# A change to a kernel

A Trainium2 kernel in raw Bass. Each change is traced through the code before it is run; then its result is given, and at the end why.

## The inputs

The reference program's inputs, by name, type and shape:

~~~text
x: float32 [32, 64, 256]
ctx_1024: float32 [32, 1601, 256]
mask_BxSxS2_bk0: bool [32, 64, 1601]
L0_xattn_Wq: float32 [256, 256]
L0_xattn_Wk: float32 [256, 256]
L0_xattn_Wv: float32 [256, 256]
L0_attn_in_proj_w: float32 [1024, 256]
L0_attn_conv_w: float32 [512, 4]
L0_attn_conv_b: float32 [512]
L0_attn_x_proj_w: float32 [33, 512]
L0_attn_A_log: float32 [512, 16]
L0_attn_D_param: float32 [512]
L0_attn_dt_w: float32 [512, 1]
L0_attn_dt_b: float32 [512]
L0_attn_out_w: float32 [256, 512]
L0_attn_ln_g: float32 [512]
L0_attn_ln_b: float32 [512]
L0_ffn_gate_weight: float32 [8, 256]
L0_ffn_shared_gate_up: float32 [1876, 256]
L0_ffn_shared_down: float32 [256, 938]
L0_ffn_experts_gate_up: float32 [8, 1876, 256]
L0_ffn_experts_down: float32 [8, 256, 938]
~~~

## The kernel

This version passes the check below. Parts that the changes do not touch are left out, as marked.

~~~python
from contextlib import ExitStack
import numpy as np
import concourse.bass as bass
from concourse import mybir
F32 = mybir.dt.float32
BF16 = mybir.dt.bfloat16
F16 = mybir.dt.float16
U8 = mybir.dt.uint8
U32 = mybir.dt.uint32
ALU = mybir.AluOpType
ACT = mybir.ActivationFunctionType
AX = mybir.AxisListType
P = 128
BATCH, SEQ, DIM = 32, 64, 256
TOKENS = BATCH * SEQ
TILES = TOKENS // P
HALVES = DIM // P
CTX = 1601
KROWS = CTX // P
KREST = CTX - KROWS * P
KT = KROWS + 1
INNER, STATE, TAPS = 512, 16, 4
Q = INNER // P
CHUNK = 512
CHUNKS = TOKENS // CHUNK
CB = CHUNK // SEQ
PADDED = SEQ + TAPS - 1
EXPERTS, TOPK, FF = 8, 2, 938
FP = 118
FG = 8
SLOTS = 256
SLOT_TILES = TOKENS * TOPK // SLOTS + EXPERTS - 1
# ... lines 33 to 36 left out
        self.sem, self.n = sem, 0
# ... lines 38 to 41 left out
def build(nc, x, ctx_rows, mask_t, wq, wk, wv_t, in_w_t, conv_w, conv_b, bc_w_t, dt_row_t, a_log,
# ... lines 43 to 46 left out
    def sem(name):
        stage_sems.append(nc.alloc_semaphore(name=name))
        return stage_sems[-1]
# ... lines 50 to 53 left out
    def sb(stack, name, shape, dt=F32):
        return stack.enter_context(nc.sbuf_tensor(name, shape, dt))
    with keep:
        xres = sb(keep, "xres", [P, TILES, DIM])
        xnT = sb(keep, "xnT", [P, HALVES, TOKENS])
        ident = sb(keep, "ident", [P, P])
# ... lines 60 to 63 left out
        banks = [keep.enter_context(nc.psum_tensor(f"bank{i}", [P, 512], F32)) for i in range(8)]
        ten_rows = [None]
        xs_rows = nc.dram_tensor("xs_rows", (SLOT_TILES * SLOTS, DIM), F32, kind="Internal").ap()
        ys_rows = nc.dram_tensor("ys_rows", (SLOT_TILES * SLOTS, DIM), F32, kind="Internal").ap()
        def layernorm(tag, stack, before=None):
            xn = sb(stack, f"xn_{tag}", [P, TILES, DIM])
# ... lines 70 to 72 left out
            xn_ready, turned, bank_free = sem(f"xn_ready_{tag}"), sem(f"turned_{tag}"), sem(f"turn_free_{tag}")
            def vector(dve):
                for i in range(TILES):
                    if before:
                        before(dve, i)
                    dve.bn_stats(stats[:, i, :], xres[:, i, :]).then_inc(stats_done, 1)
# ... lines 79 to 82 left out
                dve.reciprocal(rstd[:, :], rstd[:, :]).then_inc(rstd_done, 1)
                dve.wait_ge(rstd_done, 1)
                for i in range(TILES):
                    dve.tensor_scalar(xn[:, i, :], xres[:, i, :], meanvar[:, i, 0:1], rstd[:, i:i + 1],
                                      ALU.subtract, ALU.mult).then_inc(xn_ready, 1)
            def scalar(act):
                act.wait_ge(aggr_done, TILES)
                act.activation(rstd[:, :], meanvar[:, :, 1], ACT.Sqrt, bias=epsc[:, 0:1]).then_inc(std_done, 1)
                for g in range(TILES // 2):
                    act.wait_ge(turned, g + 1)
                    act.copy(xnT[:, :, g * 2 * P:(g + 1) * 2 * P],
                             banks[g % 2][:, :].rearrange("p (h t) -> p h t", h=HALVES)).then_inc(bank_free, 1)
            def tensor(pe):
                for g in range(TILES // 2):
                    pe.wait_ge(xn_ready, 2 * g + 2)
                    if g >= 2:
                        pe.wait_ge(bank_free, g - 1)
                    for h in range(HALVES):
                        for t in range(2):
                            at = (h * 2 + t) * P
                            last = pe.transpose(banks[g % 2][:, at:at + P],
                                                xn[:, 2 * g + t, h * P:(h + 1) * P], ident[:, :])
                    last.then_inc(turned, 1)
# ... lines 106 to 112 stand in the diff
                wk_sb = sb(first, "wk_sb", [P, HALVES, DIM])
                wqk = sb(first, "wqk", [P, HALVES, DIM])
                x_in = [sem(f"x_in{i}") for i in range(4)]
                zero = sb(first, "zero", [P, DIM])
# ... lines 117 to 123 stand in the diff
                with nc.Block() as block:
                    @block.sync
                    def _(sp):
                        for c in range(4):
                            sp.dma_start(xres[:, c * nx:(c + 1) * nx, :],
                                         x[c * nx * P:(c + 1) * nx * P, :].rearrange("(i p) d -> p i d", p=P)
                                         ).then_inc(x_in[c], 16)
                        sp.dma_start(ident[:, :], ident_in).then_inc(ident_in_s, 16)
                        for dst, src in ((wq_sb, wq), (wk_sb, wk), (wv_sb, wv_t)):
                            sp.dma_start(dst[:, :, :], src.rearrange("(h p) d -> p h d", p=P)).then_inc(w_in, 16)
                        sp.wait_ge(zero_set, 1)
                        sp.dma_start(xs_rows.rearrange("(p r) d -> p r d", p=P),
                                     zero[:, :].unsqueeze(1).broadcast_to([P, SLOT_TILES * SLOTS // P, DIM])).then_inc(xs_zeroed, 16)
                        sp.wait_ge(w_in, 48)
                        sp.wait_ge(xs_zeroed, 16)
                    @block.vector
                    def _(dve):
# ... lines 141 to 146 stand in the diff
                        sca(act)
                        for k in range(HALVES):
                            act.wait_ge(wqk_done, k + 1)
                            act.copy(wqk[:, k, :], banks[2 + k][:, 0:DIM]).then_inc(wqk_copied, 1)
# ... lines 151 to 157 stand in the diff
                        pe.wait_ge(w_in, 48)
                        ten(pe)
                        for k in range(HALVES):
                            for h in range(HALVES):
                                mm = pe.matmul(banks[2 + k][:, 0:DIM], wq_sb[:, h, k * P:(k + 1) * P], wk_sb[:, h, :],
                                               start=(h == 0), stop=(h == HALVES - 1))
                            mm.then_inc(wqk_done, 1)
                        pe.wait_ge(wqk_copied, HALVES)
                        pe.wait_ge(ln_copied, TILES // 2)
# ... lines 167 to 386 stand in the diff
            cw = sb(st, "cw", [P, Q, TAPS])
            cb = sb(st, "cb", [P, Q])
            bc_w = sb(st, "bc_w", [P, Q, 2 * STATE])
            dt_row = sb(st, "dt_row", [P, Q, P])
            a_neg = sb(st, "a_neg", [P, Q, STATE])
            dpar = sb(st, "dpar", [P, Q])
            dtw = sb(st, "dtw", [P, Q])
            dtb = sb(st, "dtb", [P, Q])
            out_w = sb(st, "out_w", [P, Q, DIM])
# ... lines 396 to 399 left out
            sel = sb(st, "sel", [6 * STATE, 2 * STATE, P // 2], U32)
# ... lines 401 to 412 left out
            with nc.Block() as block:
                @block.sync
                def _(sp):
                    for dst, src in loads:
                        with nc.allow_non_contiguous_dma("a few small vectors"):
                            sp.dma_start(dst[tuple([slice(None)] * len(dst.shape))], src).then_inc(weights_in, 16)
                    sp.wait_ge(weights_in, 16 * len(loads))
                @block.vector
                def _(dve):
# ... lines 422 to 424 left out
                    for q in range(Q):
                        dve.tensor_scalar(d_diag[:, q, :], ident[:, :], dpar[:, q:q + 1], None, ALU.mult).then_inc(small_set, 1)
                @block.scalar
                def _(act):
                    sca(act)
                    act.wait_ge(weights_in, 16 * len(loads))
                    act.activation(a_neg[:, :, :], a_neg[:, :, :], ACT.Exp).then_inc(a_exp, 1)
                    act.wait_ge(a_exp, 1)
                    act.mul(a_neg[:, :, :], a_neg[:, :, :], -1.0).then_inc(a_done, 1)
# ... lines 434 to 438 left out
            xb = sb(st, "xb", [P, Q, CHUNK])
            sz = sb(st, "sz", [P, Q, CHUNK])
            dt = sb(st, "dt", [P, Q, CHUNK])
            xdt = sb(st, "xdt", [P, Q, CHUNK])
            tmp = sb(st, "tmp", [P, Q, CHUNK])
            tmp2 = sb(st, "tmp2", [P, Q, CHUNK])
            tmp3 = sb(st, "tmp3", [P, Q, CHUNK])
            small = sb(st, "small", [P, Q, CHUNK], U8)
            bc_parts = sb(st, "bc_parts", [6 * STATE, CHUNK], BF16)
            bc_mid = sb(st, "bc_mid", [2 * STATE, CHUNK], BF16)
            bc_rest = sb(st, "bc_rest", [2 * STATE, CHUNK])
# ... lines 450 to 478 left out
            with nc.Block() as block:
                @block.tensor
                def _(pe):
# ... lines 482 to 498 left out
                    def chunk(c, first=False):
                        for k in range(2 * Q):
# ... lines 501 to 507 left out
                            for h in range(HALVES):
                                mm = pe.matmul(banks[b][:, :], in_w[:, h, k * P:(k + 1) * P],
                                               xnT[:, h, bass.ds(c * CHUNK, CHUNK)], start=(h == 0), stop=(h == HALVES - 1))
                            mm.then_inc(in_done[b], 1)
                        pe.wait_ge(in_copied[0], 2 * c + 2)
                        pe.wait_ge(in_copied[1], 2 * c + 2)
                        for q in range(Q):
                            pe.wait_ge(xb_ready, Q * c + q + 1)
                            mm = pe.matmul(banks[0][:, :], dt_row[:, q, :], xb[:, q, :], start=(q == 0), stop=(q == Q - 1))
                        mm.then_inc(dt_done, 1)
                        for q in range(Q):
                            mm = pe.matmul(banks[1][0:2 * STATE, :], bc_w[:, q, :], xb[:, q, :], start=(q == 0), stop=(q == Q - 1))
                        mm.then_inc(bc_done, 1)
# ... lines 521 to 538 left out
                        for q in range(Q):
                            pe.wait_ge(y_copied, Q * c + q + 1)
                            mm = pe.matmul(banks[0][:, :], mean_w[:, :], yc[:, q, :], start=(q == 0), stop=(q == Q - 1))
                        mm.then_inc(mean_done, 1)
                        for q in range(Q):
                            pe.wait_ge(sq_ready, Q * c + q + 1)
                            mm = pe.matmul(banks[1][:, :], mean_w[:, :], sq[:, q, :], start=(q == 0), stop=(q == Q - 1))
                        mm.then_inc(var_done, 1)
                        pe.wait_ge(yfin, Q * c + Q)
                        for t in range(CHUNK // P):
                            if t >= 2:
                                pe.wait_ge(op_added, 4 * c + t - 1)
                            for q in range(Q):
                                mm = pe.matmul(banks[2 + t % 2][:, 0:DIM], yc[:, q, t * P:(t + 1) * P], out_w[:, q, :],
                                               start=(q == 0), stop=(q == Q - 1))
                            mm.then_inc(op_done, 1)
# ... lines 555 to 559 left out
                def _(act):
                    def states(c, j, s, first=False):
# ... lines 562 to 566 left out
                        act.copy(b_sb[s][:, :], BB[s][:, :]).then_inc(b_copied[s], 1)
                        for q in range(Q):
                            if q == 0 and not first:
                                act.wait_ge(h_ready[s], Q * k)
                            act.activation(dA[s][:, q, :, 1:SEQ], dt[:, q, :].rearrange("p (b l) -> p b l", l=SEQ)[:, :, 1:SEQ],
                                           ACT.Exp, scale=a_neg[:, q, bass.ds(n, 1)]).then_inc(dA_ready[s], 1)
                    def chunk(c, first=False):
                        for k in range(2 * Q):
                            b, q = k % 4, k % Q
                            act.wait_ge(in_done[b], 2 * c + k // 4 + 1)
                            if k < Q:
                                if k == 0 and not first:
                                    act.wait_ge(conv_done, Q * c)
                                act.copy(xpad[:, q, :, TAPS - 1:PADDED],
                                         banks[b][:, :].rearrange("p (b l) -> p b l", l=SEQ)).then_inc(in_copied[b], 1)
# ... lines 582 to 624 left out
                def _(dve):
# ... lines 626 to 639 left out
                    def chunk(c, first=False):
# ... lines 641 to 653 left out
                        hi, mid, lo = (bc_parts[2 * STATE * k:2 * STATE * (k + 1), :] for k in range(3))
                        base = 5 * c
# ... lines 656 to 667 left out
                        steps = 7 * c
# ... lines 669 to 698 left out
                        for t in range(CHUNK // P):
                            dve.wait_ge(op_done, 4 * c + t + 1)
                            rows = xres[:, bass.ds(4 * c + t, 1), :].rearrange("p o d -> p (o d)")
# ... lines 702 to 725 left out
        with ExitStack() as st:
            X = EXPERTS
# ... lines 728 to 734 left out
            xh = [sb(st, f"xn_{n}", [P, HALVES, TOKENS], F16) for n in ("hi", "lo")]
            raw = [sb(st, f"raw_gu{h}", [P, 2 * FG * FP]) for h in range(HALVES)] + [sb(st, "raw_down", [FP, FG, DIM])]
            gu = [[sb(st, f"gu_{n}{w}", [P, HALVES, 2 * FG * FP], F16) for n in ("hi", "lo")] for w in range(2)]
            down = [[sb(st, f"down_{n}{w}", [FP, FG, DIM], F16) for n in ("hi", "lo")] for w in range(2)]
# ... lines 739 to 759 left out
            before = sb(small_st, "before", [P, X, TILES])
# ... lines 761 to 777 left out
            with nc.Block() as block:
# ... lines 779 to 797 left out
                def _(pe):
# ... lines 799 to 801 left out
                    for t in range(TILES):
                        for h in range(HALVES):
                            mm = pe.matmul(banks[2][:, t * X:(t + 1) * X], xnT[:, h, t * P:(t + 1) * P],
# ... lines 805 to 895 left out
            xsT = [[sb(st, f"xsT_{n}{p}", [P, HALVES, SLOTS], F16) for n in ("hi", "lo")] for p in range(2)]
            sg = [sb(st, f"sg{b}", [FP, 2, SLOTS]) for b in range(2)]
            h32 = [sb(st, f"h32_{b}", [FP, 2, SLOTS]) for b in range(2)]
            hh = [[sb(st, f"h_{n}{p}", [FP, FG, SLOTS], F16) for n in ("hi", "lo")] for p in range(2)]
# ... lines 900 to 915 left out
            GB, UB, DB, TB = banks[0:2], banks[2:4], banks[4:6], banks[6:8]
# ... lines 917 to 982 left out
                    def wait(semaphore, n):
                        if not (isinstance(n, int) and n <= 0):
                            pe.wait_ge(semaphore, n)
                    def turn(c, p):
                        pe.wait_ge(xs_in[p], 16 * c + 16)
                        wait(xs_lo[p], c)
                        for h in range(HALVES):
                            for t in range(2):
                                at = (h * 2 + t) * P
                                mm = pe.transpose(TB[p][:, at:at + P], xs_in_sb[p][:, t, h * P:(h + 1) * P], ident[:, :])
                        mm.then_inc(xs_turned[p], 1)
# ... lines 994 to 1016 left out
                    def project(m, p, u, w):
                        pe.wait_ge(w_lo[2], u + 1)
                        for b in range(2):
                            pe.wait_ge(h_lo[b], 2 * m + 2)
                        for t in range(2):
                            wait(d_taken[t], m)
                            n = 0
                            for g in range(FG):
                                for wp, hp in PASSES:
                                    mm = pe.matmul(DB[t][:, 0:DIM], hh[p][hp][:, g, t * P:(t + 1) * P], down[w][wp][:, g, :],
                                                   start=(n == 0), stop=(n == 3 * FG - 1))
                                    n += 1
                            mm.then_inc(d_done[t], 1)
# ... lines 1030 to 1040 left out
                    def wait(semaphore, n):
                        if not (isinstance(n, int) and n <= 0):
                            act.wait_ge(semaphore, n)
# ... lines 1044 to 1083 left out
                    def wait(semaphore, n):
                        if not (isinstance(n, int) and n <= 0):
                            dve.wait_ge(semaphore, n)
# ... lines 1087 to 1191 left out
~~~

## The check

Each version is built for the chip and then run in the instruction-level simulator with its race detector on. The run must end, and the outputs must be finite and agree with the reference within bounds. A version can fail by a data race, a semaphore race, a deadlock, NaN or inf, wrong values, a read of memory that it has not written, or a refusal by the build. The simulator fills memory that was never written with NaN and refuses most reads of bytes that still belong to an earlier tile.

## Change 1, to the kernel above

~~~diff
--- before.py
+++ after.py
@@ -106,7 +106,7 @@
             return vector, scalar, tensor, bank_free
         att = ExitStack()
         with att:
-            qkT = sb(att, "qkT", [P, HALVES, TOKENS])
+            qk = [sb(att, f"qk_{n}", [P, HALVES, TOKENS], F16) for n in ("hi", "lo")]
             wv_sb = sb(att, "wv_sb", [P, HALVES, DIM])
             with ExitStack() as first:
                 wq_sb = sb(first, "wq_sb", [P, HALVES, DIM])
@@ -117,7 +117,7 @@
                 zero_set, xs_zeroed = sem("zero_set"), sem("xs_zeroed")
                 ident_in_s, w_in, eps_set = sem("ident_loaded"), sem("attention_weights_loaded"), sem("eps_set")
                 wqk_done, wqk_copied = sem("wqk_done"), sem("wqk_copied")
-                qk_done, qk_copied = sem("qk_done"), sem("qk_copied")
+                qk_done, qk_hi, qk_lo = sem("qk_done"), sem("qk_hi"), sem("qk_lo")
                 nx = TILES // 4
                 vec, sca, ten, ln_copied = layernorm(
                     "a", first, lambda dve, i: dve.wait_ge(x_in[i // nx], 16) if i % nx == 0 else None)
@@ -141,6 +141,11 @@
                         dve.memset(epsc[:, :], EPS).then_inc(eps_set, 1)
                         dve.memset(zero[:, :], 0.0).then_inc(zero_set, 1)
                         vec(dve)
+                        for n in range(HALVES * CHUNKS):
+                            h, c = n % HALVES, n // HALVES
+                            dve.wait_ge(qk_hi, n + 1)
+                            dve.tensor_tensor(qk[1][:, h, c * CHUNK:(c + 1) * CHUNK], banks[4 + n % 4][:, :],
+                                              qk[0][:, h, c * CHUNK:(c + 1) * CHUNK], ALU.subtract).then_inc(qk_lo, 1)
                     @block.scalar
                     def _(act):
                         act.wait_ge(eps_set, 1)
@@ -151,7 +156,7 @@
                         for n in range(HALVES * CHUNKS):
                             h, c = n % HALVES, n // HALVES
                             act.wait_ge(qk_done, n + 1)
-                            act.copy(qkT[:, h, c * CHUNK:(c + 1) * CHUNK], banks[4 + n % 4][:, :]).then_inc(qk_copied, 1)
+                            act.copy(qk[0][:, h, c * CHUNK:(c + 1) * CHUNK], banks[4 + n % 4][:, :]).then_inc(qk_hi, 1)
                     @block.tensor
                     def _(pe):
                         pe.wait_ge(ident_in_s, 16)
@@ -167,220 +172,309 @@
                         for n in range(HALVES * CHUNKS):
                             h, c = n % HALVES, n // HALVES
                             if n >= 4:
-                                pe.wait_ge(qk_copied, n - 3)
+                                pe.wait_ge(qk_lo, n - 3)
                             for k in range(HALVES):
                                 mm = pe.matmul(banks[4 + n % 4][:, :], wqk[:, k, h * P:(h + 1) * P],
                                                xnT[:, k, c * CHUNK:(c + 1) * CHUNK],
                                                start=(k == 0), stop=(k == HALVES - 1))
                             mm.then_inc(qk_done, 1)
             with ExitStack() as st:
-                ctx_sb = [sb(st, f"ctx{s}", [P, KT, DIM]) for s in range(2)]
-                ctxT = [sb(st, f"ctxT{s}", [P, KT * HALVES, P]) for s in range(2)]
-                mask_words = [sb(st, f"mask{s}", [P, KT, SEQ // 4], U32) for s in range(2)]
+                RAW, NAT, TWO = 2, 4, 2
+                raw = [sb(st, f"ctx_raw{n}", [P, KT, DIM]) for n in range(RAW)]
+                nat = [[sb(st, f"ctx_{x}{n}", [P, KT, DIM], F16) for x in ("hi", "lo")] for n in range(NAT)]
+                ctxT = [sb(st, f"ctxT{n}", [P, KT * HALVES, 2, P], F16) for n in range(TWO)]
+                mask_words = [sb(st, f"mask{n}", [P, KT, SEQ // 4], U32) for n in range(NAT)]
                 mask_sb = [m[:, :, :].bitcast(U8) for m in mask_words]
-                sc = [sb(st, f"scores{s}", [P, KT, SEQ]) for s in range(2)]
-                rowmax = [sb(st, f"rowmax{s}", [P, KT]) for s in range(2)]
-                rowsum = [sb(st, f"rowsum{s}", [P, KT]) for s in range(2)]
-                rowinv = [sb(st, f"rowinv{s}", [P, KT]) for s in range(2)]
+                sc = [sb(st, f"scores{n}", [P, KT, SEQ]) for n in range(TWO)]
+                pr = [[sb(st, f"probs_{x}{n}", [P, KT, SEQ], F16) for x in ("hi", "lo")] for n in range(TWO)]
+                rowmax = [sb(st, f"rowmax{n}", [P, KT]) for n in range(TWO)]
+                rowsum = [sb(st, f"rowsum{n}", [P, KT]) for n in range(TWO)]
+                rowinv = [sb(st, f"rowinv{n}", [P, KT]) for n in range(TWO)]
                 fill = sb(st, "fill", [P, KT, SEQ])
-                pcT = sb(st, "pcT", [P, HALVES, P])
+                ident16 = sb(st, "ident16", [P, P], F16)
+                pcT = [sb(st, f"pcT{n}", [P, HALVES, P]) for n in range(TWO)]
+                SB, TB, PB, OB = banks[0:2], banks[2:6], banks[6], banks[7]
+                TB16 = [t[:, :].bitcast(F16) for t in TB]
+                ident16_set = sem("ident16_set")
                 own_turn = sem("own_turn")
                 cleared, fill_set = sem("padding_cleared"), sem("fill_set")
-                ctx_in = [sem(f"ctx_in{s}") for s in range(2)]
-                turned = [sem(f"ctx_turned{b}") for b in range(2)]
-                turn_free = [sem(f"turn_bank_free{b}") for b in range(2)]
-                s_done = [sem(f"scores_done{s}") for s in range(2)]
-                s_copied = [sem(f"scores_copied{s}") for s in range(2)]
-                s_masked = [sem(f"scores_masked{s}") for s in range(2)]
-                s_max = [sem(f"scores_max{s}") for s in range(2)]
-                s_shift = [sem(f"scores_shifted{s}") for s in range(2)]
-                s_exp = [sem(f"scores_exp{s}") for s in range(2)]
-                s_sum = [sem(f"scores_sum{s}") for s in range(2)]
-                s_inv = [sem(f"scores_inverse{s}") for s in range(2)]
-                p_ready = [sem(f"probs_ready{s}") for s in range(2)]
+                ctx_in = [sem(f"ctx_in{n}") for n in range(RAW)]
+                nat_hi_b, nat_hi_a = sem("ctx_hi_b"), sem("ctx_hi_a")
+                nat_lo_b, nat_lo_a = sem("ctx_lo_b"), sem("ctx_lo_a")
+                turned = sem("ctx_turned")
+                ev_act, ev_dve = sem("turned_copied_act"), sem("turned_copied_dve")
+                s_done, s_copied, s_masked = sem("scores_done"), sem("scores_copied"), sem("scores_masked")
+                s_max, s_shift, s_exp = sem("scores_max"), sem("scores_shifted"), sem("scores_exp")
+                s_sum, s_inv, p_full = sem("scores_sum"), sem("scores_inverse"), sem("probs_full")
+                p_hi, p_lo = sem("probs_hi"), sem("probs_lo")
                 pv_done, pv_copied = sem("pv_done"), sem("pv_copied")
                 o_done, o_added = sem("attention_out_done"), sem("attention_out_added")
-                GROUPS = [list(range(g, min(g + 4, KT * HALVES))) for g in range(0, KT * HALVES, 4)]
+                BLOCKS = KT * HALVES * 2
+                PER = 8
+                GROUPS = [(g, min(g + PER, BLOCKS)) for g in range(0, BLOCKS, PER)]
                 NG = len(GROUPS)
+                BY_ACT = (2, 5)
+                BY_DVE = tuple(g for g in range(NG) if g not in BY_ACT)
                 PARTS = [(0, 7), (7, KT)]
-                PAIRS = BATCH // 2
+                A, B = (0, 6), (6, KT)
+                P_SCALE = 4096.0
+                def wait(engine, semaphore, n):
+                    if not (isinstance(n, int) and n <= 0):
+                        engine.wait_ge(semaphore, n)
+                def steps(engine, step):
+                    head, tail = 2, BATCH - 2
+                    for k in range(-2, head):
+                        step(0, 0, k)
+                    with engine.Fori(0, (tail - head) // NAT) as j:
+                        for c in range(NAT):
+                            step(NAT * j, NAT // 2 * j, head + c)
+                    for k in range(tail, BATCH + 1):
+                        step(0, 0, k)
+                def exists(base, c):
+                    return not isinstance(base, int) or 0 <= c < BATCH
+                def copied(engine, base, c, g):
+                    while g < 0:
+                        g, c = g + NG, c - 1
+                    by, s_ = (BY_ACT, ev_act) if g in BY_ACT else (BY_DVE, ev_dve)
+                    wait(engine, s_, base * len(by) + c * len(by) + by.index(g) + 1 if exists(base, c) else 0)
                 with nc.Block() as block:
                     @block.sync
                     def _(sp):
-                        sp.wait_ge(cleared, 4)
-                        def load(i, s):
-                            base = (2 * i + s) * CTX
-                            rows, rest = bass.ds(base, KROWS * P), bass.ds(base + KROWS * P, KREST)
-                            sp.dma_start(ctx_sb[s][:, 0:KROWS, :],
-                                         ctx_rows[rows, :].rearrange("(p t) d -> p t d", t=KROWS)).then_inc(ctx_in[s], 16)
-                            sp.dma_start(mask_words[s][:, 0:KROWS, :],
-                                         mask_t[rows, :].rearrange("(p t) q -> p t q", t=KROWS)).then_inc(ctx_in[s], 16)
-                            sp.dma_start(ctx_sb[s][0:KREST, KROWS, :], ctx_rows[rest, :]).then_inc(ctx_in[s], 16)
-                            sp.dma_start(mask_words[s][0:KREST, KROWS, :], mask_t[rest, :]).then_inc(ctx_in[s], 16)
-                        load(0, 0)
-                        load(0, 1)
-                        with sp.Fori(1, PAIRS) as i:
-                            for s in range(2):
-                                sp.wait_ge(pv_done, 2 * i + s - 1)
-                                sp.wait_ge(s_masked[s], 2 * i)
-                                load(i, s)
+                        def load(base, c):
+                            n, m = c % RAW, c % NAT
+                            first = (base + c) * CTX
+                            rows, rest = bass.ds(first, KROWS * P), bass.ds(first + KROWS * P, KREST)
+                            wait(sp, nat_lo_a, base + c - 1)
+                            wait(sp, nat_lo_b, base + c - 1)
+                            sp.dma_start(raw[n][:, 0:KROWS, :],
+                                         ctx_rows[rows, :].rearrange("(p t) d -> p t d", t=KROWS)).then_inc(ctx_in[n], 16)
+                            sp.dma_start(mask_words[m][:, 0:KROWS, :],
+                                         mask_t[rows, :].rearrange("(p t) q -> p t q", t=KROWS)).then_inc(ctx_in[n], 16)
+                            sp.dma_start(raw[n][0:KREST, KROWS, :], ctx_rows[rest, :]).then_inc(ctx_in[n], 16)
+                            sp.dma_start(mask_words[m][0:KREST, KROWS, :], mask_t[rest, :]).then_inc(ctx_in[n], 16)
+                        sp.wait_ge(cleared, RAW + NAT)
+                        for b in range(NAT):
+                            load(0, b)
+                        with sp.Fori(0, BATCH // NAT - 1) as j:
+                            for c in range(NAT):
+                                load(NAT * j, NAT + c)
                     @block.vector
                     def _(dve):
-                        for s in range(2):
-                            dve.memset(ctx_sb[s][:, KROWS, :], 0.0).then_inc(cleared, 1)
-                            dve.memset(mask_words[s][:, KROWS, :], 0).then_inc(cleared, 1)
+                        for n in range(RAW):
+                            dve.memset(raw[n][:, KROWS, :], 0.0).then_inc(cleared, 1)
+                        for n in range(NAT):
+                            dve.memset(mask_words[n][:, KROWS, :], 0).then_inc(cleared, 1)
                         dve.memset(fill[:, :, :], 1e-9).then_inc(fill_set, 1)
+                        dve.tensor_copy(ident16[:, :], ident[:, :]).then_inc(ident16_set, 1)
                         dve.wait_ge(fill_set, 1)
-                        def softmax(i, s):
-                            for n, (a, b) in enumerate(PARTS):
-                                k = 2 * i + n + 1
-                                view = sc[s][:, a:b, :]
-                                if n == 0:
-                                    dve.wait_ge(ctx_in[s], 64 * i + 64)
-                                dve.wait_ge(s_copied[s], k)
-                                dve.sem_inc(own_turn, 1)
-                                dve.copy_predicated(view, mask_sb[s][:, a:b, :], fill[:, a:b, :]).then_inc(s_masked[s], 1)
-                                dve.wait_ge(s_masked[s], k)
-                                dve.tensor_reduce(rowmax[s][:, a:b], view, AX.X, ALU.max).then_inc(s_max[s], 1)
-                            for n, (a, b) in enumerate(PARTS):
-                                k = 2 * i + n + 1
-                                view = sc[s][:, a:b, :]
-                                dve.wait_ge(s_exp[s], k)
-                                dve.tensor_reduce(rowsum[s][:, a:b], view, AX.X, ALU.add).then_inc(s_sum[s], 1)
-                                dve.wait_ge(s_sum[s], k)
-                                dve.reciprocal(rowinv[s][:, a:b], rowsum[s][:, a:b]).then_inc(s_inv[s], 1)
-                                dve.wait_ge(s_inv[s], k)
-                                dve.tensor_tensor(view, view, rowinv[s][:, a:b].unsqueeze(2).broadcast_to([P, b - a, SEQ]),
-                                                  ALU.mult).then_inc(p_ready[s], 1)
-                        def add_out(i):
-                            dve.wait_ge(o_done, i + 1)
-                            dve.tensor_tensor(xres[:, bass.ds(i, 1), :].rearrange("p o d -> p (o d)"),
-                                              xres[:, bass.ds(i, 1), :].rearrange("p o d -> p (o d)"),
-                                              banks[7][:, 0:DIM], ALU.add).then_inc(o_added, 1)
-                        softmax(0, 0)
-                        with dve.Fori(0, PAIRS - 1) as i:
-                            softmax(i, 1)
-                            softmax(i + 1, 0)
-                            add_out(i)
-                        softmax(PAIRS - 1, 1)
-                        add_out(PAIRS - 1)
+                        def mask_max(base, c, n):
+                            a, b = PARTS[n]
+                            k = 2 * base + 2 * c + n + 1
+                            view = sc[c % TWO][:, a:b, :]
+                            dve.wait_ge(s_copied, k)
+                            dve.sem_inc(own_turn, 1)
+                            dve.copy_predicated(view, mask_sb[c % NAT][:, a:b, :], fill[:, a:b, :]).then_inc(s_masked, 1)
+                            dve.wait_ge(s_masked, k)
+                            dve.tensor_reduce(rowmax[c % TWO][:, a:b], view, AX.X, ALU.max).then_inc(s_max, 1)
+                        def sums(base, c, n):
+                            a, b = PARTS[n]
+                            k = 2 * base + 2 * c + n + 1
+                            dve.wait_ge(s_exp, k)
+                            dve.tensor_reduce(rowsum[c % TWO][:, a:b], sc[c % TWO][:, a:b, :], AX.X, ALU.add).then_inc(s_sum, 1)
+                            dve.wait_ge(s_sum, k)
+                            dve.reciprocal(rowinv[c % TWO][:, a:b], rowsum[c % TWO][:, a:b]).then_inc(s_inv, 1)
+                        def low(base, c, n):
+                            a, b = PARTS[n]
+                            dve.wait_ge(p_hi, 2 * base + 2 * c + n + 1)
+                            dve.scalar_tensor_tensor(pr[c % TWO][1][:, a:b, :], sc[c % TWO][:, a:b, :], P_SCALE,
+                                                     pr[c % TWO][0][:, a:b, :], ALU.mult, ALU.subtract).then_inc(p_lo, 1)
+                        def turned_out(base, c, groups):
+                            for g in groups:
+                                a, b = GROUPS[g]
+                                if g == 0:
+                                    wait(dve, s_done, 2 * base + 2 * c - 2)
+                                dve.wait_ge(turned, NG * base + NG * c + g + 1)
+                                dve.tensor_copy(ctxT[c % TWO][:, a // 2:b // 2, :, :],
+                                                TB16[(NG * c + g) % 4][:, 0:(b - a) * P]
+                                                .rearrange("p (b x k) -> p b x k", x=2, k=P)).then_inc(ev_dve, 1)
+                        def step(base, half, c):
+                            if exists(base, c):
+                                dve.wait_ge(ctx_in[c % RAW], 64 * half + 64 * (c // 2) + 64)
+                                mask_max(base, c, 0)
+                                mask_max(base, c, 1)
+                            if exists(base, c + 1):
+                                turned_out(base, c + 1, (0, 1))
+                            if c % 2 == 1 and exists(base, c - 3):
+                                i = half + c // 2 - 1
+                                dve.wait_ge(o_done, i + 1)
+                                rows = xres[:, bass.ds(i, 1), :].rearrange("p o d -> p (o d)")
+                                dve.tensor_tensor(rows, rows, OB[:, 0:DIM], ALU.add).then_inc(o_added, 1)
+                            if exists(base, c):
+                                sums(base, c, 0)
+                            if exists(base, c + 1):
+                                turned_out(base, c + 1, (3,))
+                            if exists(base, c):
+                                sums(base, c, 1)
+                            if exists(base, c + 1):
+                                turned_out(base, c + 1, (4,))
+                            if exists(base, c + 2):
+                                d = c + 2
+                                a, b = B
+                                dve.wait_ge(nat_hi_b, base + d + 1)
+                                dve.tensor_tensor(nat[d % NAT][1][:, a:b, :], raw[d % RAW][:, a:b, :], nat[d % NAT][0][:, a:b, :],
+                                                  ALU.subtract).then_inc(nat_lo_b, 1)
+                            if exists(base, c + 1):
+                                turned_out(base, c + 1, (6,))
+                            if exists(base, c):
+                                low(base, c, 0)
+                                low(base, c, 1)
+                        steps(dve, step)
+                        i = BATCH // 2 - 1
+                        dve.wait_ge(o_done, i + 1)
+                        dve.tensor_tensor(xres[:, i, :], xres[:, i, :], OB[:, 0:DIM], ALU.add).then_inc(o_added, 1)
                     @block.gpsimd
                     def _(pool):
-                        def shift(i, s):
-                            for n, (a, b) in enumerate(PARTS):
-                                k = 2 * i + n + 1
-                                view = sc[s][:, a:b, :]
-                                pool.wait_ge(s_max[s], k)
-                                pool.tensor_tensor(view, view, rowmax[s][:, a:b].unsqueeze(2).broadcast_to([P, b - a, SEQ]),
-                                                   ALU.subtract).then_inc(s_shift[s], 1)
-                        with pool.Fori(0, PAIRS) as i:
-                            shift(i, 0)
-                            shift(i, 1)
+                        def shift(base, c, n):
+                            a, b = PARTS[n]
+                            view = sc[c % TWO][:, a:b, :]
+                            pool.wait_ge(s_max, 2 * base + 2 * c + n + 1)
+                            pool.tensor_tensor(view, view, rowmax[c % TWO][:, a:b].unsqueeze(2).broadcast_to([P, b - a, SEQ]),
+                                               ALU.subtract).then_inc(s_shift, 1)
+                        def normalize(base, c, n):
+                            a, b = PARTS[n]
+                            view = sc[c % TWO][:, a:b, :]
+                            pool.wait_ge(s_inv, 2 * base + 2 * c + n + 1)
+                            pool.tensor_tensor(view, view, rowinv[c % TWO][:, a:b].unsqueeze(2).broadcast_to([P, b - a, SEQ]),
+                                               ALU.mult).then_inc(p_full, 1)
+                        def step(base, half, c):
+                            if exists(base, c):
+                                shift(base, c, 0)
+                                shift(base, c, 1)
+                                normalize(base, c, 0)
+                                normalize(base, c, 1)
+                            if exists(base, c + 2):
+                                d = c + 2
+                                a, b = A
+                                pool.wait_ge(nat_hi_a, base + d + 1)
+                                pool.tensor_tensor(nat[d % NAT][1][:, a:b, :], raw[d % RAW][:, a:b, :], nat[d % NAT][0][:, a:b, :],
+                                                   ALU.subtract).then_inc(nat_lo_a, 1)
+                        steps(pool, step)
                     @block.scalar
                     def _(act):
-                        def turn_out(i, s):
-                            for g, blocks in enumerate(GROUPS):
-                                n = s * NG + g
-                                act.wait_ge(turned[n % 2], NG * i + n // 2 + 1)
-                                act.copy(ctxT[s][:, blocks[0]:blocks[-1] + 1, :],
-                                         banks[n % 2][:, 0:len(blocks) * P].rearrange("p (b k) -> p b k", k=P)
-                                         ).then_inc(turn_free[n % 2], 1)
-                        def copy_scores(i, s, first=False):
-                            for n, (a, b) in enumerate(PARTS):
-                                k = 2 * i + n + 1
-                                act.wait_ge(s_done[s], k)
-                                if n == 0 and not first:
-                                    act.wait_ge(pv_done, 2 * i + s - 1)
-                                act.mul(sc[s][:, a:b, :], banks[2 + 2 * s + n][:, 0:(b - a) * SEQ]
-                                        .rearrange("p (t q) -> p t q", q=SEQ), DIM ** -0.5).then_inc(s_copied[s], 1)
-                        def exps(i, s):
-                            for n, (a, b) in enumerate(PARTS):
-                                k = 2 * i + n + 1
-                                view = sc[s][:, a:b, :]
-                                act.wait_ge(s_shift[s], k)
-                                act.activation(view, view, ACT.Exp).then_inc(s_exp[s], 1)
-                        def pv_out(i, s, first=False):
-                            act.wait_ge(pv_done, 2 * i + s + 1)
-                            if s == 0 and not first:
-                                act.wait_ge(o_done, i)
-                            act.copy(pcT[:, :, s * SEQ:(s + 1) * SEQ],
-                                     banks[6][:, 0:HALVES * SEQ].rearrange("p (h q) -> p h q", q=SEQ)
-                                     ).then_inc(pv_copied, 1)
-                        def pair(i, first=False, last=False):
-                            exps(i, 0)
-                            turn_out(i, 1)
-                            copy_scores(i, 1, first)
-                            pv_out(i, 0, first)
-                            exps(i, 1)
-                            if not last:
-                                turn_out(i + 1, 0)
-                                copy_scores(i + 1, 0)
-                            pv_out(i, 1)
-                        turn_out(0, 0)
-                        copy_scores(0, 0, first=True)
-                        pair(0, first=True)
-                        with act.Fori(1, PAIRS - 1) as i:
-                            pair(i)
-                        pair(PAIRS - 1, last=True)
+                        def copy_scores(base, c, n):
+                            a, b = PARTS[n]
+                            act.wait_ge(s_done, 2 * base + 2 * c + n + 1)
+                            wait(act, p_lo, 2 * base + 2 * c - 2)
+                            act.mul(sc[c % TWO][:, a:b, :], SB[n][:, 0:(b - a) * SEQ]
+                                    .rearrange("p (t q) -> p t q", q=SEQ), DIM ** -0.5).then_inc(s_copied, 1)
+                        def exps(base, c, n):
+                            a, b = PARTS[n]
+                            view = sc[c % TWO][:, a:b, :]
+                            act.wait_ge(s_shift, 2 * base + 2 * c + n + 1)
+                            act.activation(view, view, ACT.Exp).then_inc(s_exp, 1)
+                        def high(base, c, n):
+                            a, b = PARTS[n]
+                            act.wait_ge(p_full, 2 * base + 2 * c + n + 1)
+                            wait(act, pv_done, base + c - 1)
+                            act.mul(pr[c % TWO][0][:, a:b, :], sc[c % TWO][:, a:b, :], P_SCALE).then_inc(p_hi, 1)
+                        def rows_hi(base, half, c, tiles, done):
+                            a, b = tiles
+                            act.wait_ge(ctx_in[c % RAW], 64 * half + 64 * (c // 2) + 64)
+                            wait(act, pv_done, base + c - 3)
+                            act.copy(nat[c % NAT][0][:, a:b, :], raw[c % RAW][:, a:b, :]).then_inc(done, 1)
+                        def turned_out(base, c, g):
+                            a, b = GROUPS[g]
+                            act.wait_ge(turned, NG * base + NG * c + g + 1)
+                            act.copy(ctxT[c % TWO][:, a // 2:b // 2, :, :], TB16[(NG * c + g) % 4][:, 0:(b - a) * P]
+                                     .rearrange("p (b x k) -> p b x k", x=2, k=P)).then_inc(ev_act, 1)
+                        def step(base, half, c):
+                            if exists(base, c):
+                                copy_scores(base, c, 0)
+                                copy_scores(base, c, 1)
+                            if exists(base, c + 2):
+                                rows_hi(base, half, c + 2, B, nat_hi_b)
+                            if exists(base, c):
+                                exps(base, c, 0)
+                            if exists(base, c + 1):
+                                turned_out(base, c + 1, 2)
+                            if exists(base, c):
+                                exps(base, c, 1)
+                            if exists(base, c + 1):
+                                turned_out(base, c + 1, 5)
+                            if exists(base, c + 2):
+                                rows_hi(base, half, c + 2, A, nat_hi_a)
+                            if exists(base, c):
+                                high(base, c, 0)
+                                high(base, c, 1)
+                            if exists(base, c - 1):
+                                d = c - 1
+                                pair = half + d // 2
+                                act.wait_ge(pv_done, base + d + 1)
+                                if d % 2 == 0:
+                                    wait(act, o_done, pair - 1)
+                                act.mul(pcT[d // 2 % TWO][:, :, d % 2 * SEQ:(d % 2 + 1) * SEQ],
+                                        PB[:, 0:HALVES * SEQ].rearrange("p (h q) -> p h q", q=SEQ),
+                                        1.0 / P_SCALE).then_inc(pv_copied, 1)
+                        steps(act, step)
                     @block.tensor
                     def _(pe):
-                        def turn(i, s, first=False):
-                            pe.wait_ge(ctx_in[s], 64 * i + 64)
-                            for g, blocks in enumerate(GROUPS):
-                                n = s * NG + g
-                                if not (first and n < 2):
-                                    pe.wait_ge(turn_free[n % 2], NG * i + n // 2)
-                                for at, blk in enumerate(blocks):
-                                    t, h = blk // HALVES, blk % HALVES
-                                    mm = pe.transpose(banks[n % 2][:, at * P:(at + 1) * P],
-                                                      ctx_sb[s][:, t, h * P:(h + 1) * P], ident[:, :])
-                                mm.then_inc(turned[n % 2], 1)
-                        def scores(i, s, first=False):
-                            for n in (s * NG + NG - 1, s * NG + NG - 2):
-                                pe.wait_ge(turn_free[n % 2], NG * i + n // 2 + 1)
-                            if not first:
-                                pe.wait_ge(s_copied[s], 2 * i)
+                        PASSES = ((0, 0), (0, 1), (1, 0))
+                        def scores(base, c):
+                            copied(pe, base, c, NG - 1)
+                            copied(pe, base, c, BY_ACT[-1])
+                            wait(pe, s_copied, 2 * base + 2 * c)
                             for n, (a, b) in enumerate(PARTS):
                                 for t in range(a, b):
+                                    i = 0
                                     for h in range(HALVES):
-                                        mm = pe.matmul(banks[2 + 2 * s + n][:, (t - a) * SEQ:(t - a + 1) * SEQ],
-                                                       ctxT[s][:, t * HALVES + h, :],
-                                                       qkT[:, h, bass.ds((2 * i + s) * SEQ, SEQ)],
-                                                       start=(h == 0), stop=(h == HALVES - 1))
-                                mm.then_inc(s_done[s], 1)
-                        def weigh(i, s, first=False):
-                            pe.wait_ge(p_ready[s], 2 * i + 2)
-                            if not (first and s == 0):
-                                pe.wait_ge(pv_copied, 2 * i + s)
+                                        for cp, qp in PASSES:
+                                            mm = pe.matmul(SB[n][:, (t - a) * SEQ:(t - a + 1) * SEQ],
+                                                           ctxT[c % TWO][:, t * HALVES + h, cp, :],
+                                                           qk[qp][:, h, bass.ds((base + c) * SEQ, SEQ)],
+                                                           start=(i == 0), stop=(i == 3 * HALVES - 1))
+                                            i += 1
+                                mm.then_inc(s_done, 1)
+                        def turn(base, c):
+                            pe.wait_ge(nat_lo_a, base + c + 1)
+                            for g, (a, b) in enumerate(GROUPS):
+                                if a // 4 >= B[0] or b // 4 >= B[0]:
+                                    pe.wait_ge(nat_lo_b, base + c + 1)
+                                copied(pe, base, c, g - 4)
+                                for i in range(a, b):
+                                    t, h, x = i // 4, i // 2 % 2, i % 2
+                                    mm = pe.transpose(TB16[(NG * c + g) % 4][:, (i - a) * P:(i - a + 1) * P],
+                                                      nat[c % NAT][x][:, t, h * P:(h + 1) * P], ident16[:, :])
+                                mm.then_inc(turned, 1)
+                        def weigh(base, c):
+                            pe.wait_ge(p_lo, 2 * base + 2 * c + 2)
+                            wait(pe, pv_copied, base + c)
                             for h in range(HALVES):
+                                i = 0
                                 for t in range(KT):
-                                    mm = pe.matmul(banks[6][:, h * SEQ:(h + 1) * SEQ], ctx_sb[s][:, t, h * P:(h + 1) * P],
-                                                   sc[s][:, t, :], start=(t == 0), stop=(t == KT - 1))
+                                    for cp, pp in PASSES:
+                                        mm = pe.matmul(PB[:, h * SEQ:(h + 1) * SEQ], nat[c % NAT][cp][:, t, h * P:(h + 1) * P],
+                                                       pr[c % TWO][pp][:, t, :], start=(i == 0), stop=(i == 3 * KT - 1))
+                                        i += 1
                             mm.then_inc(pv_done, 1)
-                        def project(i, first=False):
+                        def project(i, n):
                             pe.wait_ge(pv_copied, 2 * i + 2)
-                            if not first:
-                                pe.wait_ge(o_added, i)
+                            wait(pe, o_added, i)
                             for h in range(HALVES):
-                                mm = pe.matmul(banks[7][:, 0:DIM], pcT[:, h, :], wv_sb[:, h, :],
+                                mm = pe.matmul(OB[:, 0:DIM], pcT[n][:, h, :], wv_sb[:, h, :],
                                                start=(h == 0), stop=(h == HALVES - 1))
                             mm.then_inc(o_done, 1)
-                        def pair(i, first=False, last=False):
-                            turn(i, 1, first)
-                            scores(i, 1, first)
-                            weigh(i, 0, first)
-                            if not last:
-                                turn(i + 1, 0)
-                                scores(i + 1, 0)
-                            weigh(i, 1)
-                            project(i, first)
-                        pe.wait_ge(fill_set, 1)
-                        turn(0, 0, first=True)
-                        scores(0, 0, first=True)
-                        pair(0, first=True)
-                        with pe.Fori(1, PAIRS - 1) as i:
-                            pair(i)
-                        pair(PAIRS - 1, last=True)
+                        def step(base, half, c):
+                            if c % 2 == 1 and exists(base, c - 3):
+                                project(half + c // 2 - 1, (c // 2 - 1) % TWO)
+                            if exists(base, c):
+                                scores(base, c)
+                            if exists(base, c + 1):
+                                turn(base, c + 1)
+                            if exists(base, c - 1):
+                                weigh(base, c - 1)
+                        pe.wait_ge(ident16_set, 1)
+                        steps(pe, step)
+                        project(BATCH // 2 - 1, (BATCH // 2 - 1) % TWO)
         end_of_stage()
         with ExitStack() as st:
             in_w = sb(st, "in_w", [P, HALVES, 2 * INNER])
~~~

### Trace

1. The hunks in order.
 - `qkT` becomes `qk` hi/lo F16, the same 16384 bytes per partition in total.
 - `qk_copied` becomes `qk_hi`, `qk_lo`.
 - Vector gains a residual loop reading `banks[4 + n % 4]`.
 - Scalar writes `qk[0]`.
 - Tensor waits on `qk_lo`.
 - The attention block is rewritten. It has `raw` x2, `nat` hi/lo x4, `ctxT` x2 and masks x4. `sc`, `pr`, `pcT` and the row statistics are x2, and `ident16` is new. Banks split as SB 0-1, TB 2-5, PB 6, OB 7, with new semaphores and a one-batch step pipeline.

2. First block. Scalar reads bank 4+n%4 and raises `qk_hi`. Vector waits for n+1, reads the same bank and raises `qk_lo`. Tensor at n=4 waits `qk_lo >= 1`, so bank 4 has been read by both engines, in sequence. The new instruction has one PSUM input and an SBUF F16 output, which is legal: the Trainium skill's PSUM page allows VectorE one PSUM tensor input.

3. Space per partition: raw 26624, nat 53248, ctxT 26624, masks 3328, sc 6656, pr 6656, fill 3328, ident16 256, pcT 2048, statistics 312. That is 129080. Adding xres and xnT (32768), ident 512, qk 16384 and wv 2048 gives 180792 bytes. About 32 KiB remain below 208 KiB for the small buffers left out.

4. Trip arithmetic. `steps` runs k=-2..1, then j=0..6 with base 4j and c=2..5 (k=2..29), then k=30..32. With RAW 2, NAT 4 and TWO 2, every modulus divides 4. For banks, NG=7 and 7*4j is divisible by 4, so `(NG*c+g) % 4` follows the true group number. `half` = 2j makes `half + c//2` equal k//2. In the loop c+2 reaches 31 and c-3 is used only at odd c, so from batch 0 on. Good indices.

5. Do loads overwrite live `raw` or masks? Load d waits `nat_lo_a` and `nat_lo_b >= d-1`, so both residuals of batch d-2 are done, and through `nat_hi_*` so are both Scalar reads. Mask d%4 was last read by `copy_predicated` of batch d-4. Vector itself waits `s_masked` there, then in that same step raises `nat_lo_b` for d-2. That closes the mask.

6. Can `ctx_in[n]` be met by the wrong increments? Four DMAs give 64 per batch. Batch d+2 is issued only after `nat_lo` of d, which follows Scalar's wait for all 64 of d. Vector's later wait for d therefore finds a count whose first 64 are d's own, mask included. The padding memsets reach Scalar through `cleared` = 8, then DMA, then `ctx_in`; this replaces Tensor's removed `fill_set` wait, as Tensor no longer reads the loaded rows directly.

7. `nat` reuse. `rows_hi` for d waits `pv_done >= d-3`, so weigh of d-4 is complete, and its transposes, which had waited for both residuals, precede it on the tensor queue; that engine completes matmuls in program order by the skill's TensorE page. The low halves are written only after the corresponding `nat_hi`, so they inherit this. Tiles 0-5 come from A, 6-12 from B; group (16,24) waits for B early, since b//4=6, harmlessly.

8. `ctxT` and TB. There are 52 blocks, in groups of 8: 1024 F16 is one 2 KiB bank. F16 input, F16 PSUM output, pairs aligned. Group g waits for the copy of g-4: g=4 for Vector's 0, g=5 for 1, g=6 for Scalar's 2, g=0 for the preceding batch's 3. For batch e, Vector's group 0 waits `s_done >= 2e-2`, covering scores of e-2, the last reader of that buffer. Scalar writes groups 2 and 5 of e after `copy_scores(e-1)` saw `s_done`. `scores` waits for groups 6 and 5, the last of each copier.

9. `sc`, `pr`, PSUM results. `copy_scores(c)` waits `p_lo >= 2c-2`, so batch c-2 is consumed. `high` waits `pv_done >= c-1`, so `pr` of c-2 was read. SB reuse waits `s_copied >= 2c`; PB reuse `pv_copied >= c`. Same-engine dependent pairs on Vector (mask then max, sum then reciprocal) each carry a wait. `pcT` of pair i waits `o_done >= i-1`, meaning project i-2; OB waits `o_added >= i`. At j=0 two waits evaluate to zero from a register (`pair - 1` at d=2, and `o_added` for i=0); such a wait is already satisfied.

10. Is there a cycle? Start: Scalar k=-2 splits batch 0; Pool and Vector form residuals. At k=-1 Tensor turns batch 0; Vector drains 0,1,3,4, forms batch 1's B residual (Scalar wrote its high half at the start of that step), then drains 6; Scalar drains 2 and 5. Middle step c: scores, copies, masks, maxima. Then Tensor's groups 0-3 of c+1 need c's copies; 4 and 5 need Vector's (0,1), issued before `sums`. Scalar's group 2 lies between the two exponentials and depends on no sum. Group 6 needs only that copy. High needs Pool's normalization, which needs `s_inv`, already past. Weigh c-1 then raises `pv_done`, releasing Scalar's last item.
 Odd steps: Tensor's project waits for pcT of c-2, which Scalar wrote at the end of step c-1; Vector's addition follows `o_done`. Last: k=31 projects pair 14, k=32 weighs batch 31, project(15) follows with the final addition. No cycle.

11. Values. Scores use hi·hi, hi·lo, lo·hi for both operands with matching index order. Each accumulation in `scores` and `weigh` runs i from 0 to 5, or 0 to 38, with start and stop at the ends; the groups in a bank run one after another, so a bit clear spoils no open sum. Probabilities at most 1 become at most 4096 in F16; `low` forms sc*4096 minus the high part, and `pcT` divides by 4096. Padding rows are zero, so they contribute nothing. Omitted lo·lo terms are about 2^-22 relative.

12. Legality. Pool touches only SBUF; matmuls mix F16 with F16 into fp32; PSUM F16 reads are aligned; no reduction writes F16. Whether four batches of unrolled register expressions strain the builder cannot be seen here.

13. The riskiest new access is the mask buffer overwritten by load d with no wait of its own; Vector's `s_masked` wait ahead of `nat_lo_b` closes it. No fault was found, so the forecast is that the version should pass, with residual doubt about builder limits.

Verdict before the run: it passes the check (chance of passing: 84 in 100).

### Result

The version passed the check.

## Why change 1 passed

A near version failed with a data race:

~~~text
RaceCondition: Single-core race (core 0)
READ(xres) without proper synchronization with prior op WRITE(xres) which is DVE instruction #595, but this READ is only synchronized with DVE instructions through #594.
Prior Instruction I-841 : DVE TensorTensor wait:S[attention_out_done]>=16 out=[dt.float32@xres_set+3840:[[4096, 128], [1, 256]]] in=[dt.float32@xres_set+3840:[[4096, 128], [1, 256]], dt.float32@bank7_set:[[512, 128], [1, 256]]] op=AluOpType.add  update:S[attention_out_added]++1
[cut]
~~~

From that version to this one:

~~~diff
--- before.py
+++ after.py
@@ -305,4 +305,9 @@
                             if exists(base, c + 1):
                                 turned_out(base, c + 1, (0, 1))
+                            if c % 2 == 1 and exists(base, c - 3):
+                                i = half + c // 2 - 1
+                                dve.wait_ge(o_done, i + 1)
+                                rows = xres[:, bass.ds(i, 1), :].rearrange("p o d -> p (o d)")
+                                dve.tensor_tensor(rows, rows, OB[:, 0:DIM], ALU.add).then_inc(o_added, 1)
                             if exists(base, c):
                                 sums(base, c, 0)
@@ -324,9 +329,4 @@
                                 low(base, c, 0)
                                 low(base, c, 1)
-                            if c % 2 == 0 and exists(base, c - 2):
-                                i = half + c // 2 - 1
-                                dve.wait_ge(o_done, i + 1)
-                                rows = xres[:, bass.ds(i, 1), :].rearrange("p o d -> p (o d)")
-                                dve.tensor_tensor(rows, rows, OB[:, 0:DIM], ALU.add).then_inc(o_added, 1)
                         steps(dve, step)
                         i = BATCH // 2 - 1
~~~

The place most easily broken is the count of residual additions at the end of the pipeline. In the passing version Vector adds under `if c % 2 == 1 and exists(base, c - 3):`. Odd steps 3 to 31 give `i` = 0 to 14. Step 33 is never run, so the code after `steps(dve, step)` is the only writer that adds pair 15. Each slot of `xres` is read and written once in this block, so no addition reads what an earlier one wrote.

The near version used `if c % 2 == 0 and exists(base, c - 2):`. Even steps 2 to 32 give `i` = 0 to 15, and the tail adds pair 15 again. The message fits: offset 3840 is 15 × 256, and the wait is `attention_out_done` >= 16. The cut message does not name the reader. It is likely the tail addition, because its `o_done` wait is already met and no line between the two waits on `o_added`.

The rule comes from the message, and the Trainium skill's VectorE page agrees: one Vector instruction after another does not make a read-after-write safe without a semaphore. From the code, a wait alone would still have left pair 15 added twice (not run).

On a chip. No chip run of this version is shown, and a pass in the simulator leaves that open.

The trace in hindsight. The forecast was right. Step 10 came nearest the deciding count: "k=31 projects pair 14", then project(15) with the final addition. It counted projections, though, and did not show that Vector's in-step additions stop at 14; step 4 checked that odd steps begin at batch 0. Step 13 named mask reuse as the riskiest access, while the near failure lay in the additions.

Step 6 is false in "`cleared` = 8": RAW + NAT = 2 + 4 = 6, matching the six memsets. Its ordering argument survives. Step 12's "matmuls mix F16 with F16" is too broad: it holds for `scores` and `weigh`, but `project` multiplies fp32 `pcT` by fp32 `wv_sb`, as the earlier version did. Step 3's total, 180792 bytes, recounts correctly.

The pass settles step 12's doubt about builder limits and step 3's about the small buffers left out.

To carry over. When a pipelined loop is peeled into head, loop and tail, list the index of every read-modify-write across all three parts, per engine, and check that each slot is updated exactly as often as the computation asks; a repeated slot on Vector also needs a wait or an explicit drain between the two updates.
